# A change to a kernel

A Trainium2 kernel in raw Bass. Each change is traced through the code before it is run; then its result is given, and at the end why.

## The inputs

From the reference program:

~~~python
kernel_name = 'mk_rec_standalone_d1_rec_r8_4ff927'
_drawn_inputs = setup_inputs
def setup_inputs(seed: int=0):
    np.random.seed(seed)
    _w = jnp.asarray
    def _rec_inputs():
        import jax
        import jax.numpy as jnp
        _rk = jax.random.key(seed)
        r_feature_emb = -0.000611745 + 1.00059 * jax.random.normal(jax.random.fold_in(_rk, 1), (512, 39, 64), jnp.float32)
        return r_feature_emb
    r_feature_emb = _rec_inputs()
    def _L0_rec_setup():
        import jax, jax.numpy as jnp
        import numpy as np
        B, F, D = (1024, 39, 64)
        UNITS = [64, 64, 64]
        key = jax.random.key(seed)
        ks = jax.random.split(key, 16)
        inp = {'feature_emb': jax.random.normal(ks[0], (B, F, D), dtype=jnp.float32)}
        for i in range(3):
            inp[f'gw{i + 1}'] = jax.random.normal(ks[1 + i], (D, D), dtype=jnp.float32) * (1.0 / np.sqrt(D))
            inp[f'gb{i + 1}'] = jnp.zeros((D,), dtype=jnp.float32)
        m_prev = F
        for i, u in enumerate(UNITS):
            fan_in = F * m_prev
            inp[f'cw{i + 1}'] = jax.random.normal(ks[5 + i], (u, F, m_prev), dtype=jnp.float32) * (1.0 / np.sqrt(fan_in))
            inp[f'cb{i + 1}'] = jnp.zeros((u,), dtype=jnp.float32)
            m_prev = u
        inp['fcW'] = jax.random.normal(ks[9], (1, sum(UNITS)), dtype=jnp.float32) * (1.0 / np.sqrt(sum(UNITS)))
        inp['fcb'] = jnp.zeros((1,), dtype=jnp.float32)
        return inp
    _L0_rec_all = _L0_rec_setup()
    _L0_rec_in = {k: v for k, v in _L0_rec_all.items() if k in ('gw1', 'gb1', 'gw2', 'gb2', 'gw3', 'gb3', 'cw1', 'cb1', 'cw2', 'cb2', 'cw3', 'cb3', 'fcW', 'fcb')}
    del _L0_rec_all
    return {'r_feature_emb': r_feature_emb, 'L0_rec_gw1': _L0_rec_in['gw1'], 'L0_rec_gb1': _L0_rec_in['gb1'], 'L0_rec_gw2': _L0_rec_in['gw2'], 'L0_rec_gb2': _L0_rec_in['gb2'], 'L0_rec_gw3': _L0_rec_in['gw3'], 'L0_rec_gb3': _L0_rec_in['gb3'], 'L0_rec_cw1': _L0_rec_in['cw1'], 'L0_rec_cb1': _L0_rec_in['cb1'], 'L0_rec_cw2': _L0_rec_in['cw2'], 'L0_rec_cb2': _L0_rec_in['cb2'], 'L0_rec_cw3': _L0_rec_in['cw3'], 'L0_rec_cb3': _L0_rec_in['cb3'], 'L0_rec_fcW': _L0_rec_in['fcW'], 'L0_rec_fcb': _L0_rec_in['fcb']}
def setup_inputs(seed=0):
    import zlib
    import numpy as np
    out = dict(_drawn_inputs(seed))
    spreads = {'L0_rec_gb1': (0.0, 0.1),
     'L0_rec_gb2': (0.0, 0.1),
     'L0_rec_gb3': (0.0, 0.1),
     'L0_rec_cb1': (0.0, 0.1),
     'L0_rec_cb2': (0.0, 0.1),
     'L0_rec_cb3': (0.0, 0.1)}
    factors = {}
    for name, (base, spread) in spreads.items():
        noise = np.random.default_rng([zlib.crc32(name.encode()), seed]).standard_normal(out[name].shape)
        drawn = base * np.exp(spread * noise) if base else spread * noise
        out[name] = jnp.asarray(drawn.astype(out[name].dtype))
    for name, factor in factors.items():
        out[name] = (out[name] * factor).astype(out[name].dtype)
    return out
~~~

## The kernel

This version passes the check below.

~~~python
from contextlib import ExitStack
import numpy as np
import concourse.bass as bass
from concourse import mybir
F32 = mybir.dt.float32
F32R = mybir.dt.float32r
ALU = mybir.AluOpType
ACT = mybir.ActivationFunctionType
AX_X = mybir.AxisListType.X
B, F, D = 512, 39, 64
O = 64
SIDE_B = 8
N = SIDE_B * D
PAIRS = B // (2 * SIDE_B)
U1, V1 = 6, 20
J1, I1 = -(-F // V1), -(-F // U1)
GROUPS = ((0, 4), (4, 3))
GROUP = 4
U2, V2 = 8, 16
J2, I2 = -(-F // U2), O // V2
K1, K2 = U1 * V1, U2 * V2
REST = 64
KH = REST + F
POOL_TILES = 2
UNITS1, UNITS2 = len(GROUPS) * J1, J2
ORDER = [(1, 0), (1, 1), (2, 0), (1, 2), (2, 1), (2, 2), (1, 3), (2, 3), (2, 4)]
UNITS = len(ORDER)
T_X2 = 1
T_G = 2
T_H = 3
T_X1 = UNITS - 1
T_SPREAD = 0
T_W3 = (0, 3)
T_LAST1 = ORDER.index((1, UNITS1 - 1))
SEL = J1 * K1 + J2 * K2 + I2 * K2
QUARTERS = 4
QB = SIDE_B // QUARTERS
SPREADS = 2 * I2
BUFS = 3
assert UNITS % BUFS == 0 and UNITS1 + UNITS2 == UNITS
def tiles_of(layer, number):
    if layer == 2:
        return number, 0, I2
    group, j = divmod(number, J1)
    return j, *GROUPS[group]
class Step:
    def __init__(self, n, static, trip=0):
        self.n, self.static, self.trip = n, static, trip
        self.has1 = static < PAIRS
        self.has2 = static >= 1
        self.has_h = 1 <= static < PAIRS - 1
        self.slots = [t for t, (layer, _) in enumerate(ORDER) if (layer == 1 and self.has1) or (layer == 2 and self.has2)]
        self.before = 0 if static == 0 else (n - 1) * UNITS + UNITS1
        self.before_static = 0 if static == 0 else (static - 1) * UNITS + UNITS1
    def unit(self, t):
        k = self.slots.index(t)
        return (*ORDER[t], self.before + k, self.before_static + k)
def side_ahead(step, following, t, sides):
    units, side = divmod(sides, 2)
    k = step.slots.index(t) + units
    if k < len(step.slots):
        return step, step.unit(step.slots[k]), side
    if following is None:
        return None
    return following, following.unit(following.slots[k - len(step.slots)]), side
def steps_of(eng, run, last=PAIRS):
    first = 2
    for n in range(first):
        run(Step(n, n), Step(n + 1, n + 1))
    trips = (PAIRS - 1 - first) // BUFS
    with eng.Fori(0, trips) as trip:
        for k in range(BUFS):
            n = first + k
            run(Step(trip * BUFS + n, n, trip), Step(trip * BUFS + n + 1, n + 1, trip))
    for n in range(first + trips * BUFS, last + 1):
        run(Step(n, n), Step(n + 1, n + 1) if n < last else None)
def wait(eng, sem, value):
    if not isinstance(value, int) or value > 0:
        eng.wait_ge(sem, value)
def cin_kernel(nc, x0t, x0h, gw, c1_in, c2_in, cw3, cols, rows, sel_in, out):
    with ExitStack() as ctx:
        def sb(name, shape, dt=F32):
            return ctx.enter_context(nc.sbuf_tensor(name, shape, dt))
        def sem(name):
            return ctx.enter_context(nc.semaphore(name))
        x0t_sb = sb("x0t_sb", [D + 1, BUFS, 2 * SIDE_B * F])
        x0rep = sb("x0rep", [K1, BUFS, GROUP, 2 * N])
        gw_sb = sb("gw_sb", [D + 1, 3 * D])
        c1 = sb("c1", [K1, J1, I1, O])
        c2 = sb("c2", [K2, J2, I2, O])
        w3 = sb("w3", [KH, 2 * O])
        w3t = sb("w3t", [O, F])
        cols_sb = sb("cols_sb", [128, 8])
        rows_sb = sb("rows_sb", [2, 2 * O + 1])
        sel_raw = sb("sel_raw", [128, SEL + O])
        sel = sb("sel", [128, SEL], F32R)
        hsplit = sb("hsplit", [128, BUFS, 2, 2, N], F32R)
        h3 = sb("h3", [KH, BUFS, N])
        x1split = sb("x1split", [128, 2, N], F32R)
        x1rep = sb("x1rep", [K2, 2, I2, N])
        hpool = sb("hpool", [K2, BUFS, N])
        prod = sb("prod", [128, BUFS, 2, I2, N])
        g_sb = sb("g_sb", [128, N])
        x2g = sb("x2g", [128, N])
        x1sum = sb("x1sum", [128, PAIRS * SIDE_B])
        ysum = sb("ysum", [128, PAIRS * SIDE_B])
        x1tot = sb("x1tot", [128, PAIRS * SIDE_B])
        cb1d = sb("cb1d", [128, 1])
        const_row = sb("const_row", [2, O])
        const_y = sb("const_y", [2, 2])
        y_sb = sb("y_sb", [2, PAIRS * SIDE_B])
        ps = ctx.enter_context(nc.psum_tensor("ps", [128, 8, N], F32))
        acc1, acc2, misc, g_bank = ps[:, 3, :], ps[:, 4, :], (ps[:, 5, :], ps[:, 6, :], ps[:, 7, :]), ps[:, 7, :]
        cb1, cb2, fc2 = cols_sb[:, 0:1], cols_sb[:, 1:2], cols_sb[:, 2:3]
        fc1_sides, one_sides = cols_sb[:, 3:5], cols_sb[:, 5:7]
        sel1 = sel[:, 0:J1 * K1].rearrange("k (j p) -> k j p", j=J1)
        sel2 = sel[:, J1 * K1:J1 * K1 + J2 * K2].rearrange("k (j p) -> k j p", j=J2)
        fc3, ident = cols_sb[0:O, 7:8], sel_raw[0:O, SEL:SEL + O]
        sel_x = sel[:, J1 * K1 + J2 * K2:].rearrange("k (i p) -> k i p", i=I2)
        gw_in = sem("gw_in")
        sel_in_1 = sem("sel_in_1")
        sel_in_2 = sem("sel_in_2")
        c1_loaded = sem("c1_loaded")
        constants_in = sem("constants_in")
        w3_in = sem("w3_in")
        x0t_in = [sem(f"x0t_in{k}") for k in range(BUFS)]
        x0rep_in = [sem(f"x0rep_in{k}") for k in range(BUFS)]
        zeros_first = sem("zeros_first")
        zeros_rest = sem("zeros_rest")
        sel_done = sem("sel_done")
        w3_flat = sem("w3_flat")
        w3_flat_copied = sem("w3_flat_copied")
        w3_turned = sem("w3_turned")
        w3_done = sem("w3_done")
        h_made = sem("h_made")
        h_head = sem("h_head")
        h_rest = sem("h_rest")
        spread = sem("spread")
        hpool_copied = sem("hpool_copied")
        multiplied = sem("multiplied")
        pool_multiplied = sem("pool_multiplied")
        contracted = sem("contracted")
        x1_head = sem("x1_head")
        x1_rest = sem("x1_rest")
        x1_spread = sem("x1_spread")
        x1_copied = sem("x1_copied")
        g_made = sem("g_made")
        g_copied = sem("g_copied")
        x2_taken = sem("x2_taken")
        sums_done = sem("sums_done")
        tables_loaded = sem("tables_loaded")
        const_steps = sem("const_steps")
        prep = sem("prep")
        y_made = sem("y_made")
        y_done = sem("y_done")
        y_out = sem("y_out")
        def rep_bank(u, side):
            return ps[:, (2 * u + side) % BUFS, :]
        first_banks = ((*misc, acc2), (*misc, acc1))
        w3_bank = misc[0]
        def acc1_of(step):
            return acc1 if step.static else acc2
        def x0_group(eng, step, number, side):
            group, j = divmod(number, J1)
            g = len(GROUPS) * step.static + group
            if j == 0:
                eng.wait_ge(x0rep_in[g % BUFS], (step.trip * len(GROUPS) + g // BUFS + 1) * (16 * U1))
            return x0rep[:, g % BUFS, 0:GROUPS[group][1], side * N:(side + 1) * N]
        block = ctx.enter_context(nc.Block())
        @block.sync
        def _(sp):
            def unit_number(n, t):
                return t if isinstance(n, int) and n == 0 else (n - 1) * UNITS + UNITS1 + t
            def load_x0t(m, buf, reused):
                if reused:
                    sp.wait_ge(h_made, (m - BUFS + 1) * QUARTERS)
                sp.dma_start(x0t_sb[:, buf, :], x0t[:, bass.ds(m * (2 * SIDE_B * F), 2 * SIDE_B * F)]).then_inc(x0t_in[buf], 16)
            def load_group(m, group, buf, last_reader):
                if last_reader is not None:
                    sp.wait_ge(multiplied, 2 * (last_reader + 1))
                    sp.wait_ge(pool_multiplied, last_reader + 1)
                i0, tiles = GROUPS[group]
                for u in range(U1):
                    rows_ = x0h.rearrange("(i u) n -> u i n", u=U1)[u, i0:i0 + tiles, bass.ds(m * (2 * N), 2 * N)]
                    sp.dma_start(x0rep[u * V1:(u + 1) * V1, buf, 0:tiles, :],
                                 rows_.unsqueeze(0).to_broadcast([V1, tiles, 2 * N])).then_inc(x0rep_in[buf], 16)
            def load_pair(m, static):
                load_x0t(m, static % BUFS, static >= BUFS)
                if static == 2:
                    before0, before1 = unit_number(0, UNITS1 - 1), unit_number(1, 1)
                else:
                    before0, before1 = unit_number(m - 2, T_LAST1), unit_number(m - 1, 1)
                load_group(m, 0, 2 * static % BUFS, before0)
                load_group(m, 1, (2 * static + 1) % BUFS, before1)
            sp.dma_start(gw_sb[:, :], gw[:, :]).then_inc(gw_in, 16)
            load_x0t(0, 0, False)
            load_x0t(1, 1, False)
            first = J1 * K1
            sp.dma_start(sel_raw[:, 0:first], sel_in[:, 0:first]).then_inc(sel_in_1, 16)
            load_group(0, 0, 0, None)
            sp.dma_start(c1[:, :, :, :].rearrange("p j i o -> p (j i o)"), c1_in[:, :]).then_inc(c1_loaded, 16)
            sp.dma_start(cols_sb[:, :], cols[:, :]).then_inc(constants_in, 16)
            sp.dma_start(sel_raw[:, first:], sel_in[:, first:]).then_inc(sel_in_2, 16)
            sp.dma_start(c2[:, :, :, :].rearrange("p j i o -> p (j i o)"), c2_in[:, :]).then_inc(constants_in, 16)
            sp.dma_start(rows_sb[:, :], rows[:, :]).then_inc(constants_in, 16)
            sp.dma_start(x1rep[0:O, :, :, :].rearrange("p s i n -> p (s i n)")[:, 0:F * O], cw3[:, :]).then_inc(w3_in, 16)
            load_group(0, 1, 1, None)
            load_group(1, 0, 2, None)
            load_group(1, 1, 0, unit_number(0, 1))
            load_pair(2, 2)
            trips = (PAIRS - 3) // BUFS
            with sp.Fori(0, trips) as trip:
                for k in range(BUFS):
                    load_pair(trip * BUFS + 3 + k, 3 + k)
            for m in range(3 + trips * BUFS, PAIRS):
                load_pair(m, m)
            sp.wait_ge(y_done, 1)
            sp.dma_start(out.rearrange("(n s b) o -> s n (b o)", s=2, b=SIDE_B),
                         y_sb[:, :].rearrange("s (n b) -> s n b", b=SIDE_B)).then_inc(y_out, 16)
            sp.wait_ge(y_out, 16)
        @block.tensor
        def _(pe):
            def make_h(q, bank, buf, uses):
                if q == 0:
                    pe.wait_ge(x0t_in[buf], uses * 16)
                for b in range(QB):
                    for side in range(2):
                        row = side * SIDE_B + q * QB + b
                        last = nc.tensor.matmul(bank[side * REST:side * REST + F, b * 3 * D:(b + 1) * 3 * D],
                                                x0t_sb[:, buf, row * F:(row + 1) * F], gw_sb[:, :], start=True, stop=True)
                last.then_inc(h_made, 1)
            def spread_h(step, unit, side):
                layer, number, u, us = unit
                pair_static = step.static if layer == 1 else step.static - 1
                if layer == 1 and number == 0 and side == 0:
                    pe.wait_ge(h_rest, (step.n + 1) * QUARTERS)
                wait(pe, multiplied, 2 * u + side - BUFS + 1)
                j, k = tiles_of(layer, number)[0], (K1, K2)[layer - 1]
                lhs = (sel1, sel2)[layer - 1][0:KH, j, :]
                nc.tensor.matmul(rep_bank(us, side)[0:k, :], lhs, hsplit[0:KH, pair_static % BUFS, side, layer - 1, :],
                                 start=True, stop=True).then_inc(spread, 1)
            def spread_x1(k):
                side, i = divmod(k, I2)
                nc.tensor.matmul(misc[k % 3][:, :], sel_x[:, i, :], x1split[:, side, :], start=True, stop=True).then_inc(x1_spread, 1)
            def before_spread_x1(k, step):
                n = step.n
                if k >= 3:
                    pe.wait_ge(x1_copied, (n - 1) * SPREADS + k - 2)
                elif k == 2:
                    wait(pe, g_copied, n - 1)
                elif step.static < PAIRS:
                    pe.wait_ge(h_rest, n * QUARTERS + QUARTERS - 1 + k)
                else:
                    pe.wait_ge(x1_copied, (n - 1) * SPREADS)
            def contract(step, t, between):
                layer, number, u, us = step.unit(t)
                j, i0, tiles = tiles_of(layer, number)
                acc, c, k, units = (acc1_of(step), c1, K1, UNITS1) if layer == 1 else (acc2, c2, K2, UNITS2)
                if number == 0:
                    if layer == 1:
                        wait(pe, x1_rest, step.n if step.static >= 2 else 0)
                    else:
                        wait(pe, x2_taken, step.n - 1)
                pe.wait_ge(multiplied, 2 * (u + 1))
                for i in range(tiles):
                    if i == tiles - POOL_TILES:
                        pe.wait_ge(pool_multiplied, u + 1)
                    for side in range(2):
                        last = nc.tensor.matmul(acc[side * O:(side + 1) * O, :], c[:, j, i0 + i, :], prod[0:k, us % BUFS, side, i, :],
                                                start=(number == 0 and i == 0), stop=(number == units - 1 and i == tiles - 1))
                    if i == tiles - 1:
                        last.then_inc(contracted, 1)
                    if between:
                        between(i)
            def make_w3(t):
                if t == T_W3[0]:
                    pe.wait_ge(w3_in, 16)
                    pe.wait_ge(constants_in, 48)
                    cw3_rows = x1rep[0:O, :, :, :].rearrange("p s i n -> p (s i n)")
                    pe.wait_ge(h_rest, QUARTERS + 1)
                    for h in range(F):
                        last = nc.tensor.matmul(w3_bank[0:O, h:h + 1], cw3_rows[:, h * O:(h + 1) * O], fc3, start=True, stop=True)
                    last.then_inc(w3_flat, 1)
                elif t == T_W3[1]:
                    pe.wait_ge(w3_flat_copied, 1)
                    pe.wait_ge(sel_in_2, 16)
                    pe.wait_ge(sel_done, 2)
                    for side in range(2):
                        last = nc.tensor.matmul(w3_bank[side * REST:side * REST + F, O:2 * O], w3t[:, :], ident, start=True, stop=True)
                    last.then_inc(w3_turned, 1)
            def run(step, following):
                n = step.n
                def spread_two(i):
                    if i == 0:
                        pe.wait_ge(x1_rest, n)
                        if step.static == 1:
                            pe.wait_ge(w3_done, 1)
                    for k in (2 * i, 2 * i + 1):
                        before_spread_x1(k, step)
                        spread_x1(k)
                def spread_ahead(t):
                    for sides in (BUFS, BUFS + 1):
                        found = side_ahead(step, following, t, sides)
                        if found:
                            spread_h(*found)
                for t in range(UNITS):
                    present = t in step.slots
                    if present:
                        spread_ahead(t)
                    if t == T_G and step.has2:
                        pe.wait_ge(x1_copied, n * SPREADS)
                        nc.tensor.matmul(g_bank, w3[:, :], h3[0:KH, (step.static - 1) % BUFS, :],
                                         start=True, stop=True).then_inc(g_made, 1)
                    if T_H <= t < T_H + QUARTERS and step.has_h:
                        q = t - T_H
                        if q < 2:
                            wait(pe, x1_copied, n * SPREADS)
                        else:
                            pe.wait_ge(h_rest, (n + 1) * QUARTERS + q - 1)
                        m = step.static + 1
                        make_h(q, misc[q % 2], m % BUFS, step.trip + m // BUFS + 1)
                    spreads, between = t == T_SPREAD and step.has2, step.static >= 2
                    if present:
                        contract(step, t, spread_two if spreads and between else None)
                    if spreads and not (present and between):
                        for i in range(I2):
                            spread_two(i)
                    if step.static == 0:
                        make_w3(t)
            pe.wait_ge(gw_in, 16)
            for q in range(QUARTERS):
                make_h(q, first_banks[0][q], 0, 1)
            def second_pair(q):
                if q < len(misc):
                    pe.wait_ge(h_rest, q + 1)
                make_h(q, first_banks[1][q], 1, 1)
            second_pair(0)
            pe.wait_ge(sel_done, 1)
            first = Step(0, 0)
            for side in range(BUFS):
                spread_h(first, first.unit(side // 2), side % 2)
            for q in range(1, QUARTERS):
                second_pair(q)
            pe.wait_ge(c1_loaded, 16)
            steps_of(pe, run)
            pe.wait_ge(sums_done, 1)
            nc.tensor.matmul(misc[1][0:2, 0:PAIRS * SIDE_B], one_sides, ysum[:, :], start=True, stop=False)
            nc.tensor.matmul(misc[1][0:2, 0:PAIRS * SIDE_B], fc1_sides, x1tot[:, :], start=False, stop=True).then_inc(y_made, 1)
        @block.scalar
        def _(act):
            def heads(q, bank, m, buf):
                act.wait_ge(h_made, m * QUARTERS + q + 1)
                cut = slice(q * QB * D, (q + 1) * QB * D)
                for side in range(2):
                    rows_ = slice(side * REST, side * REST + F)
                    src = bank[rows_, 0:QB * 3 * D].rearrange("h (b l e) -> h b l e", b=QB, l=3)
                    dst = hsplit[rows_, buf, side, :, cut].rearrange("h l (b e) -> h b l e", b=QB)
                    nc.scalar.copy(dst, src[:, :, 0:2, :])
                    last = nc.scalar.copy(h3[rows_, buf, cut].rearrange("h (b e) -> h b e", b=QB), src[:, :, 2, :])
                last.then_inc(h_head, 1)
            def copy_for_pool(step, unit):
                layer, number, u, us = unit
                k = (K1, K2)[layer - 1]
                act.wait_ge(spread, 2 * (u + 1))
                wait(act, pool_multiplied, u - BUFS + 1)
                nc.scalar.copy(hpool[0:k, us % BUFS, :], rep_bank(us, 1)[0:k, :]).then_inc(hpool_copied, 1)
            def run(step, following):
                n = step.n
                for t in range(UNITS):
                    if t in step.slots:
                        found = side_ahead(step, following, t, BUFS)
                        if found:
                            copy_for_pool(*found[0:2])
                    if t == T_G and step.has2:
                        act.wait_ge(g_made, n)
                        wait(act, x2_taken, n - 1)
                        nc.scalar.activation(g_sb[:, :], g_bank, ACT.Identity, bias=fc2).then_inc(g_copied, 1)
                    if T_H <= t < T_H + QUARTERS and step.has_h:
                        heads(t - T_H, misc[(t - T_H) % 2], n + 1, (step.static + 1) % BUFS)
                    if t == T_LAST1 and step.has1:
                        act.wait_ge(contracted, step.unit(T_LAST1)[2] + 1)
                        for side in range(2):
                            half = slice(side * O, (side + 1) * O)
                            last = nc.scalar.activation(x1split[half, side, :], acc1_of(step)[half, :], ACT.Identity, bias=cb1[half, :])
                        last.then_inc(x1_head, 1)
                    if t == T_SPREAD and step.has2:
                        if step.static == 1:
                            act.wait_ge(w3_flat, 1)
                        for k in range(SPREADS):
                            side, i = divmod(k, I2)
                            act.wait_ge(x1_spread, (n - 1) * SPREADS + k + 1)
                            nc.scalar.copy(x1rep[:, side, i, :], misc[k % 3][:, :]).then_inc(x1_copied, 1)
            act.wait_ge(zeros_first, 1)
            nc.scalar.copy(x2g[0:1, 0:1], w3[0:1, 0:1]).then_inc(tables_loaded, 1)
            act.wait_ge(zeros_first, 3)
            for q in range(QUARTERS):
                heads(q, first_banks[0][q], 0, 0)
            act.wait_ge(zeros_rest, 2)
            heads(0, first_banks[1][0], 1, 1)
            first = Step(0, 0)
            copy_for_pool(first, first.unit(0))
            for q in range(1, QUARTERS):
                heads(q, first_banks[1][q], 1, 1)
            act.wait_ge(constants_in, 48)
            steps_of(act, run)
        @block.vector
        def _(dve):
            def rests(q, bank, m, buf):
                dve.wait_ge(h_head, m * QUARTERS + q + 1)
                cut = slice(q * QB * D, (q + 1) * QB * D)
                for side in range(2):
                    here, there = slice(side * REST, side * REST + F), slice((1 - side) * REST, (1 - side) * REST + F)
                    src = bank[here, 0:QB * 3 * D].rearrange("h (b l e) -> h b l e", b=QB, l=3)
                    head = hsplit[here, buf, side, :, cut].bitcast(F32).rearrange("h l (b e) -> h b l e", b=QB)
                    rest = hsplit[there, buf, side, :, cut].rearrange("h l (b e) -> h b l e", b=QB)
                    last = nc.vector.tensor_tensor(out=rest, in0=src[:, :, 0:2, :], in1=head, op=ALU.subtract)
                last.then_inc(h_rest, 1)
            def multiply(step, t):
                layer, number, u, us = step.unit(t)
                j, i0, tiles = tiles_of(layer, number)
                k = (K1, K2)[layer - 1]
                if number == 0 and layer == 2:
                    dve.wait_ge(x1_copied, step.n * SPREADS)
                wait(dve, contracted, u - BUFS + 1)
                for side in range(2):
                    own = tiles - side * POOL_TILES
                    dve.wait_ge(spread, 2 * u + side + 1)
                    if layer == 1:
                        x = x0_group(dve, step, number, side)[:, 0:own, :]
                    else:
                        x = x1rep[:, side, 0:own, :]
                    if side == 1:
                        dve.wait_ge(hpool_copied, u + 1)
                    h = rep_bank(us, side)[0:k, :].unsqueeze(1).to_broadcast([k, own, N])
                    nc.vector.tensor_tensor(out=prod[0:k, us % BUFS, side, 0:own, :], in0=h, in1=x, op=ALU.mult).then_inc(multiplied, 1)
            def by_row(ap):
                return ap.rearrange("p (b e) -> p b e", e=D)
            def take_x1(step):
                n, acc = step.n, acc1_of(step)
                dve.wait_ge(x1_head, n + 1)
                nc.vector.tensor_reduce(x1sum[:, bass.ds(n * SIDE_B, SIDE_B)], by_row(acc), AX_X, ALU.add)
                for side in range(2):
                    here, there = slice(side * O, (side + 1) * O), slice((1 - side) * O, (2 - side) * O)
                    last = nc.vector.scalar_tensor_tensor(out=x1split[there, side, :], in0=acc[here, :], scalar=cb1[here, :],
                                                          in1=x1split[here, side, :].bitcast(F32), op0=ALU.add, op1=ALU.subtract)
                last.then_inc(x1_rest, 1)
            def take_x2(m, end_of_units):
                dve.wait_ge(contracted, end_of_units)
                dve.wait_ge(g_copied, m + 1)
                nc.vector.scalar_tensor_tensor(out=x2g[:, :], in0=acc2[:, :], scalar=cb2, in1=g_sb[:, :],
                                               op0=ALU.add, op1=ALU.mult).then_inc(x2_taken, 1)
                dve.wait_ge(x2_taken, m + 1)
                nc.vector.tensor_reduce(ysum[:, bass.ds(m * SIDE_B, SIDE_B)], by_row(x2g[:, :]), AX_X, ALU.add).then_inc(prep, 1)
            def first_extras(t):
                if t == 0:
                    dve.wait_ge(zeros_rest, 2)
                    for q in range(2):
                        rests(q, first_banks[1][q], 1, 1)
                if t == 1:
                    for q in range(2, QUARTERS):
                        rests(q, first_banks[1][q], 1, 1)
                    dve.wait_ge(sel_in_2, 16)
                    nc.vector.tensor_copy(sel[:, J1 * K1:], sel_raw[:, J1 * K1:SEL]).then_inc(sel_done, 1)
                if t == T_W3[1]:
                    dve.wait_ge(w3_flat, 1)
                    nc.vector.tensor_copy(w3t[:, :], w3_bank[0:O, 0:F]).then_inc(w3_flat_copied, 1)
                if t == T_LAST1:
                    dve.wait_ge(constants_in, 48)
                    nc.vector.tensor_tensor(out=const_row[:, :], in0=rows_sb[:, 0:O], in1=rows_sb[:, O:2 * O], op=ALU.mult).then_inc(const_steps, 1)
                    dve.wait_ge(const_steps, 1)
                    nc.vector.tensor_reduce(const_y[:, 0:1], const_row[:, :], AX_X, ALU.add).then_inc(const_steps, 1)
                    dve.wait_ge(const_steps, 2)
                    nc.vector.tensor_scalar(const_y[:, 1:2], const_y[:, 0:1], float(D), rows_sb[:, 2 * O:2 * O + 1],
                                            ALU.mult, ALU.add).then_inc(const_steps, 1)
                    nc.vector.tensor_scalar(cb1d[:, :], cb1, float(D), None, ALU.mult).then_inc(const_steps, 1)
            def run(step, following):
                for t in range(UNITS):
                    if t in step.slots:
                        multiply(step, t)
                    if step.static == 0:
                        first_extras(t)
                    if step.static == 1 and t == T_SPREAD:
                        dve.wait_ge(w3_turned, 1)
                        for side in range(2):
                            rows_ = slice(side * REST, side * REST + F)
                            last = nc.vector.tensor_copy(w3[rows_, side * O:(side + 1) * O], w3_bank[rows_, O:2 * O])
                        last.then_inc(w3_done, 1)
                        take_x1(Step(0, 0))
                    if t == T_X2 and step.static >= 2:
                        take_x2(step.n - 2, step.before)
                    if T_H < t <= T_H + QUARTERS and step.has_h:
                        rests(t - 1 - T_H, misc[(t - 1 - T_H) % 2], step.n + 1, (step.static + 1) % BUFS)
                    if t == T_X1 and step.has1 and step.static:
                        take_x1(step)
            nc.vector.memset(w3[:, :], 0.0).then_inc(zeros_first, 1)
            nc.vector.memset(hsplit[:, 0, :, :, :].rearrange("p s l n -> p (s l n)").bitcast(F32), 0.0).then_inc(zeros_first, 1)
            nc.vector.memset(h3[:, 0, :], 0.0).then_inc(zeros_first, 1)
            dve.wait_ge(sel_in_1, 16)
            nc.vector.tensor_copy(sel[:, 0:J1 * K1], sel_raw[:, 0:J1 * K1]).then_inc(sel_done, 1)
            dve.wait_ge(zeros_first, 3)
            for q in range(QUARTERS):
                rests(q, first_banks[0][q], 0, 0)
            steps_of(dve, run)
            last_step = Step(PAIRS, PAIRS)
            take_x2(PAIRS - 1, last_step.before + UNITS2)
            dve.wait_ge(const_steps, 4)
            dve.wait_ge(x1_rest, PAIRS)
            nc.vector.tensor_scalar(x1tot[:, :], x1sum[:, :], cb1d[:, :], None, ALU.add).then_inc(prep, 1)
            dve.wait_ge(prep, PAIRS + 1)
            nc.vector.tensor_copy(const_row[:, 0:1], const_y[:, 1:2]).then_inc(sums_done, 1)
            dve.wait_ge(y_made, 1)
            dve.wait_ge(sums_done, 1)
            nc.vector.tensor_scalar(y_sb[:, :], misc[1][0:2, 0:PAIRS * SIDE_B], const_row[:, 0:1], None, ALU.add).then_inc(y_done, 1)
        @block.gpsimd
        def _(pool):
            nc.gpsimd.memset(hsplit[:, 1:BUFS, :, :, :].rearrange("p k s l n -> p (k s l n)").bitcast(F32), 0.0).then_inc(zeros_rest, 1)
            nc.gpsimd.memset(h3[:, 1:BUFS, :].rearrange("p k n -> p (k n)"), 0.0).then_inc(zeros_rest, 1)
            def run(step, following):
                for t in step.slots:
                    layer, number, u, us = step.unit(t)
                    j, i0, tiles = tiles_of(layer, number)
                    k = (K1, K2)[layer - 1]
                    if layer == 1:
                        x = x0_group(pool, step, number, 1)
                    else:
                        if number == 0:
                            pool.wait_ge(x1_copied, step.n * SPREADS)
                        x = x1rep[:, 1, :, :]
                    wait(pool, contracted, u - BUFS + 1)
                    pool.wait_ge(hpool_copied, u + 1)
                    h = hpool[0:k, us % BUFS, :].unsqueeze(1).to_broadcast([k, POOL_TILES, N])
                    nc.gpsimd.tensor_tensor(out=prod[0:k, us % BUFS, 1, tiles - POOL_TILES:tiles, :], in0=h,
                                            in1=x[:, tiles - POOL_TILES:tiles, :], op=ALU.mult).then_inc(pool_multiplied, 1)
            steps_of(pool, run)
def kernel(**inputs):
    import concourse.bacc as bacc
    from concourse.bass_utils import run_bass_kernel_spmd
    p = {k: np.asarray(v) for k, v in inputs.items()}
    x0, fc = p["r_feature_emb"], p["L0_rec_fcW"]
    gw = np.concatenate([np.concatenate([p[f"L0_rec_gw{l}"], p[f"L0_rec_gb{l}"][None]], 0) for l in (1, 2, 3)], 1)
    w = p["L0_rec_cw1"].transpose(1, 2, 0)
    c1 = np.zeros((J1 * V1, I1 * U1, O), np.float32)
    c1[:F, :F] = w
    c1 = c1.reshape(J1, V1, I1, U1, O).transpose(3, 1, 0, 2, 4).reshape(K1, -1)
    x0h = np.zeros((I1 * U1, B * D), np.float32)
    x0h[:F] = x0.transpose(1, 0, 2).reshape(F, -1)
    c2 = np.zeros((J2 * U2, I2, V2, O), np.float32)
    c2[:F] = p["L0_rec_cw2"].transpose(1, 2, 0).reshape(F, I2, V2, O)
    c2 = c2.reshape(J2, U2, I2, V2, O).transpose(1, 3, 0, 2, 4).reshape(K2, -1)
    cols = np.zeros((128, 8), np.float32)
    cols[:O, 7] = fc[0, 2 * O:]
    for side in range(2):
        half = slice(side * O, (side + 1) * O)
        cols[half, 0], cols[half, 1], cols[half, 2] = p["L0_rec_cb1"], p["L0_rec_cb2"], fc[0, O:2 * O]
        cols[half, 3 + side], cols[half, 5 + side] = fc[0, :O], 1.0
    rows = np.stack([np.concatenate([fc[0, 2 * O:], p["L0_rec_cb3"], p["L0_rec_fcb"]])] * 2)
    sel1, sel2, sel_x = (np.zeros((128, n, k), np.float32) for n, k in ((J1, K1), (J2, K2), (I2, K2)))
    for h in range(F):
        for row in (h, REST + h):
            sel1[row, h // V1, h % V1::V1] = 1.0
            sel2[row, h // U2, (h % U2) * V2:(h % U2 + 1) * V2] = 1.0
    for m in range(O):
        for row in (m, REST + m):
            sel_x[row, m // V2, m % V2::V2] = 1.0
    sel = np.concatenate([a.reshape(128, -1) for a in (sel1, sel2, sel_x)] + [np.eye(128, O, dtype=np.float32)], 1)
    x0t = np.ones((D + 1, B * F), np.float32)
    x0t[:D] = x0.transpose(2, 0, 1).reshape(D, -1)
    arrays = {
        "x0t": x0t, "x0h": x0h, "gw": gw, "c1": c1,
        "c2": c2, "cw3": p["L0_rec_cw3"].reshape(O, -1), "cols": cols, "rows": rows, "sel": sel,
    }
    arrays = {k: np.ascontiguousarray(v) for k, v in arrays.items()}
    nc = bacc.Bacc("TRN2", target_bir_lowering=False, num_devices=1)
    args = [nc.dram_tensor(f"{k}_dram", a.shape, mybir.dt.from_np(a.dtype), kind="ExternalInput").ap() for k, a in arrays.items()]
    y = nc.dram_tensor("y_dram", (B, 1), F32, kind="ExternalOutput").ap()
    cin_kernel(nc, *args, y)
    result = run_bass_kernel_spmd(nc, [{f"{k}_dram": a for k, a in arrays.items()}], core_ids=[0])
    return result.results[0]["y_dram"]
~~~

## The check

Each version is built for the chip and then run in the instruction-level simulator with its race detector on. The run must end, and the outputs must be finite and agree with the reference within bounds. A version can fail by a data race, a semaphore race, a deadlock, NaN or inf, wrong values, a read of memory that it has not written, or a refusal by the build. The simulator fills memory that was never written with NaN and refuses most reads of bytes that still belong to an earlier tile.

## Change 1, to the kernel above

~~~diff
--- before.py
+++ after.py
@@ -1,4 +1,5 @@
 from contextlib import ExitStack
+from functools import partial
 import numpy as np
 import concourse.bass as bass
 from concourse import mybir
@@ -49,6 +50,8 @@
         self.has1 = static < PAIRS
         self.has2 = static >= 1
         self.has_h = 1 <= static < PAIRS - 1
+        self.spreads_before = 1 <= static < PAIRS
+        self.spreads_own = static == PAIRS - 1
         self.slots = [t for t, (layer, _) in enumerate(ORDER) if (layer == 1 and self.has1) or (layer == 2 and self.has2)]
         self.before = 0 if static == 0 else (n - 1) * UNITS + UNITS1
         self.before_static = 0 if static == 0 else (static - 1) * UNITS + UNITS1
@@ -150,7 +153,7 @@
         sums_done = sem("sums_done")
         tables_loaded = sem("tables_loaded")
         const_steps = sem("const_steps")
-        prep = sem("prep")
+        ysum_done = sem("ysum_done")
         y_made = sem("y_made")
         y_done = sem("y_done")
         y_out = sem("y_out")
@@ -160,6 +163,8 @@
         w3_bank = misc[0]
         def acc1_of(step):
             return acc1 if step.static else acc2
+        def acc2_of(step):
+            return acc2 if step.static < PAIRS else acc1
         def x0_group(eng, step, number, side):
             group, j = divmod(number, J1)
             g = len(GROUPS) * step.static + group
@@ -242,25 +247,24 @@
             def spread_x1(k):
                 side, i = divmod(k, I2)
                 nc.tensor.matmul(misc[k % 3][:, :], sel_x[:, i, :], x1split[:, side, :], start=True, stop=True).then_inc(x1_spread, 1)
-            def before_spread_x1(k, step):
-                n = step.n
+            def before_spread_x1(k, own, n):
                 if k >= 3:
                     pe.wait_ge(x1_copied, (n - 1) * SPREADS + k - 2)
                 elif k == 2:
                     wait(pe, g_copied, n - 1)
-                elif step.static < PAIRS:
+                elif not own:
                     pe.wait_ge(h_rest, n * QUARTERS + QUARTERS - 1 + k)
                 else:
                     pe.wait_ge(x1_copied, (n - 1) * SPREADS)
             def contract(step, t, between):
                 layer, number, u, us = step.unit(t)
                 j, i0, tiles = tiles_of(layer, number)
-                acc, c, k, units = (acc1_of(step), c1, K1, UNITS1) if layer == 1 else (acc2, c2, K2, UNITS2)
+                acc, c, k, units = (acc1_of(step), c1, K1, UNITS1) if layer == 1 else (acc2_of(step), c2, K2, UNITS2)
                 if number == 0:
                     if layer == 1:
                         wait(pe, x1_rest, step.n if step.static >= 2 else 0)
                     else:
-                        wait(pe, x2_taken, step.n - 1)
+                        wait(pe, x2_taken, step.n - 1 if step.static < PAIRS else 0)
                 pe.wait_ge(multiplied, 2 * (u + 1))
                 for i in range(tiles):
                     if i == tiles - POOL_TILES:
@@ -290,13 +294,13 @@
                     last.then_inc(w3_turned, 1)
             def run(step, following):
                 n = step.n
-                def spread_two(i):
+                def spread_two(n, own, i):
                     if i == 0:
                         pe.wait_ge(x1_rest, n)
                         if step.static == 1:
                             pe.wait_ge(w3_done, 1)
                     for k in (2 * i, 2 * i + 1):
-                        before_spread_x1(k, step)
+                        before_spread_x1(k, own, n)
                         spread_x1(k)
                 def spread_ahead(t):
                     for sides in (BUFS, BUFS + 1):
@@ -319,12 +323,14 @@
                             pe.wait_ge(h_rest, (n + 1) * QUARTERS + q - 1)
                         m = step.static + 1
                         make_h(q, misc[q % 2], m % BUFS, step.trip + m // BUFS + 1)
-                    spreads, between = t == T_SPREAD and step.has2, step.static >= 2
+                    spread_now = t == T_SPREAD and step.spreads_before
+                    behind = spread_now and step.static == 1
                     if present:
-                        contract(step, t, spread_two if spreads and between else None)
-                    if spreads and not (present and between):
+                        contract(step, t, partial(spread_two, n, False) if spread_now and not behind else
+                                 partial(spread_two, n + 1, True) if t == T_X1 and step.spreads_own else None)
+                    if behind:
                         for i in range(I2):
-                            spread_two(i)
+                            spread_two(n, False, i)
                     if step.static == 0:
                         make_w3(t)
             pe.wait_ge(gw_in, 16)
@@ -344,8 +350,9 @@
             pe.wait_ge(c1_loaded, 16)
             steps_of(pe, run)
             pe.wait_ge(sums_done, 1)
-            nc.tensor.matmul(misc[1][0:2, 0:PAIRS * SIDE_B], one_sides, ysum[:, :], start=True, stop=False)
-            nc.tensor.matmul(misc[1][0:2, 0:PAIRS * SIDE_B], fc1_sides, x1tot[:, :], start=False, stop=True).then_inc(y_made, 1)
+            nc.tensor.matmul(misc[1][0:2, 0:PAIRS * SIDE_B], fc1_sides, x1tot[:, :], start=True, stop=False)
+            pe.wait_ge(ysum_done, PAIRS)
+            nc.tensor.matmul(misc[1][0:2, 0:PAIRS * SIDE_B], one_sides, ysum[:, :], start=False, stop=True).then_inc(y_made, 1)
         @block.scalar
         def _(act):
             def heads(q, bank, m, buf):
@@ -364,6 +371,11 @@
                 act.wait_ge(spread, 2 * (u + 1))
                 wait(act, pool_multiplied, u - BUFS + 1)
                 nc.scalar.copy(hpool[0:k, us % BUFS, :], rep_bank(us, 1)[0:k, :]).then_inc(hpool_copied, 1)
+            def copy_x1(m):
+                for k in range(SPREADS):
+                    side, i = divmod(k, I2)
+                    act.wait_ge(x1_spread, m * SPREADS + k + 1)
+                    nc.scalar.copy(x1rep[:, side, i, :], misc[k % 3][:, :]).then_inc(x1_copied, 1)
             def run(step, following):
                 n = step.n
                 for t in range(UNITS):
@@ -383,13 +395,12 @@
                             half = slice(side * O, (side + 1) * O)
                             last = nc.scalar.activation(x1split[half, side, :], acc1_of(step)[half, :], ACT.Identity, bias=cb1[half, :])
                         last.then_inc(x1_head, 1)
-                    if t == T_SPREAD and step.has2:
+                    if t == T_SPREAD and step.spreads_before:
                         if step.static == 1:
                             act.wait_ge(w3_flat, 1)
-                        for k in range(SPREADS):
-                            side, i = divmod(k, I2)
-                            act.wait_ge(x1_spread, (n - 1) * SPREADS + k + 1)
-                            nc.scalar.copy(x1rep[:, side, i, :], misc[k % 3][:, :]).then_inc(x1_copied, 1)
+                        copy_x1(n - 1)
+                    if t == T_X1 and step.spreads_own:
+                        copy_x1(n)
             act.wait_ge(zeros_first, 1)
             nc.scalar.copy(x2g[0:1, 0:1], w3[0:1, 0:1]).then_inc(tables_loaded, 1)
             act.wait_ge(zeros_first, 3)
@@ -419,8 +430,6 @@
                 layer, number, u, us = step.unit(t)
                 j, i0, tiles = tiles_of(layer, number)
                 k = (K1, K2)[layer - 1]
-                if number == 0 and layer == 2:
-                    dve.wait_ge(x1_copied, step.n * SPREADS)
                 wait(dve, contracted, u - BUFS + 1)
                 for side in range(2):
                     own = tiles - side * POOL_TILES
@@ -428,6 +437,8 @@
                     if layer == 1:
                         x = x0_group(dve, step, number, side)[:, 0:own, :]
                     else:
+                        if number == 0:
+                            dve.wait_ge(x1_copied, step.n * SPREADS - (1 - side) * I2)
                         x = x1rep[:, side, 0:own, :]
                     if side == 1:
                         dve.wait_ge(hpool_copied, u + 1)
@@ -444,13 +455,13 @@
                     last = nc.vector.scalar_tensor_tensor(out=x1split[there, side, :], in0=acc[here, :], scalar=cb1[here, :],
                                                           in1=x1split[here, side, :].bitcast(F32), op0=ALU.add, op1=ALU.subtract)
                 last.then_inc(x1_rest, 1)
-            def take_x2(m, end_of_units):
+            def take_x2(m, acc, end_of_units):
                 dve.wait_ge(contracted, end_of_units)
                 dve.wait_ge(g_copied, m + 1)
-                nc.vector.scalar_tensor_tensor(out=x2g[:, :], in0=acc2[:, :], scalar=cb2, in1=g_sb[:, :],
+                nc.vector.scalar_tensor_tensor(out=x2g[:, :], in0=acc[:, :], scalar=cb2, in1=g_sb[:, :],
                                                op0=ALU.add, op1=ALU.mult).then_inc(x2_taken, 1)
                 dve.wait_ge(x2_taken, m + 1)
-                nc.vector.tensor_reduce(ysum[:, bass.ds(m * SIDE_B, SIDE_B)], by_row(x2g[:, :]), AX_X, ALU.add).then_inc(prep, 1)
+                nc.vector.tensor_reduce(ysum[:, bass.ds(m * SIDE_B, SIDE_B)], by_row(x2g[:, :]), AX_X, ALU.add).then_inc(ysum_done, 1)
             def first_extras(t):
                 if t == 0:
                     dve.wait_ge(zeros_rest, 2)
@@ -486,8 +497,8 @@
                             last = nc.vector.tensor_copy(w3[rows_, side * O:(side + 1) * O], w3_bank[rows_, O:2 * O])
                         last.then_inc(w3_done, 1)
                         take_x1(Step(0, 0))
-                    if t == T_X2 and step.static >= 2:
-                        take_x2(step.n - 2, step.before)
+                    if t == (T_X2 if step.has1 else T_G) and step.static >= 2:
+                        take_x2(step.n - 2, acc2, step.before)
                     if T_H < t <= T_H + QUARTERS and step.has_h:
                         rests(t - 1 - T_H, misc[(t - 1 - T_H) % 2], step.n + 1, (step.static + 1) % BUFS)
                     if t == T_X1 and step.has1 and step.static:
@@ -502,15 +513,12 @@
                 rests(q, first_banks[0][q], 0, 0)
             steps_of(dve, run)
             last_step = Step(PAIRS, PAIRS)
-            take_x2(PAIRS - 1, last_step.before + UNITS2)
             dve.wait_ge(const_steps, 4)
             dve.wait_ge(x1_rest, PAIRS)
-            nc.vector.tensor_scalar(x1tot[:, :], x1sum[:, :], cb1d[:, :], None, ALU.add).then_inc(prep, 1)
-            dve.wait_ge(prep, PAIRS + 1)
-            nc.vector.tensor_copy(const_row[:, 0:1], const_y[:, 1:2]).then_inc(sums_done, 1)
+            nc.vector.tensor_scalar(x1tot[:, :], x1sum[:, :], cb1d[:, :], None, ALU.add).then_inc(sums_done, 1)
+            take_x2(PAIRS - 1, acc2_of(last_step), last_step.before + UNITS2)
             dve.wait_ge(y_made, 1)
-            dve.wait_ge(sums_done, 1)
-            nc.vector.tensor_scalar(y_sb[:, :], misc[1][0:2, 0:PAIRS * SIDE_B], const_row[:, 0:1], None, ALU.add).then_inc(y_done, 1)
+            nc.vector.tensor_scalar(y_sb[:, :], misc[1][0:2, 0:PAIRS * SIDE_B], const_y[:, 1:2], None, ALU.add).then_inc(y_done, 1)
         @block.gpsimd
         def _(pool):
             nc.gpsimd.memset(hsplit[:, 1:BUFS, :, :, :].rearrange("p k s l n -> p (k s l n)").bitcast(F32), 0.0).then_inc(zeros_rest, 1)
~~~

### Trace

1. The diff, in order.
 - Import of `partial`.
 - Two `Step` flags: `spreads_before` (1 ≤ static < 32) and `spreads_own` (static == 31).
 - Semaphore `prep` becomes `ysum_done`.
 - `acc2_of` sends layer 2 of step 32 to bank 3 (`acc1`) instead of bank 4.
 - `before_spread_x1` takes `own, n`; `contract` uses `acc2_of` and drops the `x2_taken` wait in step 32.
 - `spread_two` takes `n, own`; pair 31's x1 spreads move from step 32 into step 31's contract at t = 8.
 - The tail matmuls into `misc[1]` swap order, with a `ysum_done` wait between them.
 - ACT gets `copy_x1`, also run at t = 8 of step 31.
 - DVE's `x1_copied` wait becomes one per side.
 - `take_x2` gets `acc`, and runs at t = 2 in step 32.
 - The DVE tail signals `sums_done` from `x1tot`, drops the copy to `const_row`, and reads `const_y[:, 1:2]` directly.

2. Constants. PAIRS = 32, J1 = 2, UNITS1 = 4, UNITS2 = 5, UNITS = 9, I2 = 4, SPREADS = 8. Slots t = 0..8 are (1,0) (1,1) (2,0) (1,2) (2,1) (2,2) (1,3) (2,3) (2,4). Step 32 has t = 2, 4, 5, 7, 8 only. Its first unit is 31*9+4 = 283, and step 31's t = 8 is unit 282. `Fori` uses statics 2..4 for n = 2..28; n = 29..32 are unrolled, so static 31 and 32 occur only as literals.

3. Spread counts. For n = 1..31 PE spreads at t = 0 and ACT runs `copy_x1(n - 1)`, waiting `m * SPREADS + k + 1` = (n-1)*8+k+1, as before. Through n = 31 that gives 248. Step 31 at t = 8 adds k = 0..7 on PE, and ACT `copy_x1(31)` waits 249..256. Step 32 adds none on either engine. The t = 8 unit is (2,4) with 4 tiles, so `between(i)` for i = 0..3 issues all eight. `partial(spread_two, n + 1, True)` called with i binds n = 32, own = True. Step 1 takes the `behind` branch with its `w3_done` wait, as before. The counts agree.

4. Do the early spreads overwrite a live misc bank (5, 6, 7)? k = 0, 1 wait `x1_copied` ≥ 31*8 = 248, so ACT has finished reading the previous spreads. Step 31 has no h (`has_h` needs static < 31), and the t = 0 spreads of step 31 already waited `h_rest` 127 and 128, the final total. k = 2 on bank 7 waits `g_copied` ≥ 31, which is the g copy of step 31's t = 2. k = 3 waits 249, so bank 5 has been copied, and so on up to k = 7 with 253, the copy of k = 4 on bank 6. Each bank is free when it is written.

5. Does ACT now overwrite `x1rep` while pair 30's products still read it? DVE's last read is unit 282, and PE's contract waits `multiplied` ≥ 566 before any tile, hence before k = 0. Pool's last read is side 1, tiles 2 and 3, overwritten by k = 6, 7. PE issues those at i = 3, after `pe.wait_ge(pool_multiplied, u + 1)` = 283 at i = 2. ACT copies only after `x1_spread`, so the order carries over. k = 4, 5 touch side 1 tiles 0, 1, read by DVE only (own = 2). This closes on that i = 2 wait.

6. `x1split` for pair 31: the ACT head is at t = 6 and the DVE rest is in `take_x1` at t = 8, bringing `x1_rest` to 32. `spread_two` waits `x1_rest` ≥ n = 32 at i = 0. Nothing writes `x1split` later.

7. Could step 31's t = 8 deadlock?
 - PE first issues `spread_ahead`: unit 283 side 1 (multiplied ≥ 565) and unit 284 side 0 (≥ 566). DVE reaches these with unit 282, whose spreads were issued earlier.
 - DVE then runs `take_x1`, needing `x1_head` 32 from ACT t = 6.
 - ACT at t = 8 first copies for pool unit 283: spread ≥ 568, just issued, and pool_multiplied ≥ 281. It then enters `copy_x1`.
 - Pool unit 282 needs hpool_copied 283, from ACT t = 7, and contracted 280.
 - PE's waits on x1_copied and pool_multiplied are all served by these. No cycle.

8. Step 32, t = 2. DVE's unit 283 waits contracted 281, spread 567, x1_copied 252, then spread 568, x1_copied 256, hpool_copied 284; all come from step 31. PE's spread_ahead waits multiplied 567 and 568, then g waits x1_copied 256 and writes bank 7, whose last spread (k = 5) has been copied. ACT copies for unit 284, then waits g_made 32 and x2_taken 31. DVE supplies x2_taken 31 through `take_x2(30, acc2, 283)`, waiting contracted 283 and g_copied 31, both from step 31. Steps 0..31 contribute 4+31*9 = 283 contractions. No wait looks forward.

9. Is bank 3 free when step 32's layer 2 begins with `start=True`? Its readers are ACT's x1 head and DVE's `take_x1` of step 31. PE passed `x1_rest` ≥ 32 in step 31's t = 8 spreads, and DVE waited `x1_head` before that. The reduce precedes the incrementing instruction on DVE's strict FIFO, with pipeline-flush spacing between them. Bank 4 is meanwhile read by `take_x2(30)`, and PE no longer writes it, so the dropped x2_taken wait protects nothing. Bank collisions are absent: PE uses 3, rep banks 0..2 and 7, while DVE reads 4 and the guarded rep banks.

10. The split `x1_copied` wait: side 0 waits n*8-4 = (n-1)*8+4. ACT copies k = 0..3 fill side 0 in FIFO order, and one engine alone increments, so 4 more means exactly those. Side 1 waits n*8. At n = 1 the values are 4 and 8. Pool keeps its own n*8 wait.

11. Final `take_x2(31, acc1, 288)`: contracted reaches 283+5 = 288, and g_copied 32 comes from ACT. The stt has one PSUM tensor input (bank 3) and SBUF `g_sb`, both at partition 0. `x2g` was last read by the m = 30 reduce. Later DVE multiplies feed the contractions behind 288, which orders the overwrite.

12. Tail. `x1tot` follows const_steps 4 and x1_rest 32; its completion gives `sums_done` 1, the only increment. PE's first matmul writes bank 6 with start=True. The last reader of that bank was copy k = 7, covered by PE's x1_copied 256 wait. The second matmul waits `ysum_done` 32: m = 0..30 in steps 2..32, plus m = 31, makes 32, all by DVE. It accumulates onto bits that the first one set, in the same bank and columns, with nothing between them in that bank. The sum is unchanged by the swap.

13. Does `const_y[:, 1:2]` have a completed writer? It is the third const step, and DVE waited const_steps ≥ 4. It is a [2,1] fp32 pointer scalar beside a [2,256] PSUM input, which is legal. `y_made` orders bank 6 for DVE. PE waits sums_done before DVE waits y_made, and DVE issues every ysum reduce first, so there is no cycle. No `prep` use remains among the printed lines.

14. Weighing: nothing found stays open. The riskiest new access is ACT's early overwrite of `x1rep` side 1 tiles 2 and 3 in step 31, closed by `pe.wait_ge(pool_multiplied, u + 1)` at i = 2 before spreads 6 and 7. Next is the reuse of bank 3, closed by `pe.wait_ge(x1_rest, n)` with n = 32. The forecast is that the version passes.

Verdict before the run: it passes the check (chance of passing: 94 in 100).

### Result

The version passed the check.

## Why change 1 passed

A near version deadlocked:

~~~text
DeadlockException: Deadlock detected!
simulate(): machine quiescent with 49 timeline(s) still parked — deadlock:
  core 0 I-2020: parked on SemWait { wait: SyncWait { sync_type: semaphore, id: 121, ant_name: Some("h_rest"), wait_mode: sem_ge_imm, wait_value: Some(131), wait_reg: None }, receive_overhead_ns: 29 }
  core 0 I-2877: parked on SemWait { wait: SyncWait { sync_type: semaphore, id: 129, ant_name: Some("x1_spread"), wait_mode: sem_ge_imm, wait_value: Some(249), wait_reg: None }, receive_overhead_ns: 8 }
[cut]
~~~

From that version to this one:

~~~diff
--- before.py
+++ after.py
@@ -248,10 +248,10 @@
                 side, i = divmod(k, I2)
                 nc.tensor.matmul(misc[k % 3][:, :], sel_x[:, i, :], x1split[:, side, :], start=True, stop=True).then_inc(x1_spread, 1)
-            def before_spread_x1(k, step, n):
+            def before_spread_x1(k, own, n):
                 if k >= 3:
                     pe.wait_ge(x1_copied, (n - 1) * SPREADS + k - 2)
                 elif k == 2:
                     wait(pe, g_copied, n - 1)
-                elif step.spreads_before:
+                elif not own:
                     pe.wait_ge(h_rest, n * QUARTERS + QUARTERS - 1 + k)
                 else:
@@ -295,5 +295,5 @@
             def run(step, following):
                 n = step.n
-                def spread_two(n, i):
+                def spread_two(n, own, i):
                     if i == 0:
                         pe.wait_ge(x1_rest, n)
@@ -301,5 +301,5 @@
                             pe.wait_ge(w3_done, 1)
                     for k in (2 * i, 2 * i + 1):
-                        before_spread_x1(k, step, n)
+                        before_spread_x1(k, own, n)
                         spread_x1(k)
                 def spread_ahead(t):
@@ -327,9 +327,9 @@
                     behind = spread_now and step.static == 1
                     if present:
-                        contract(step, t, partial(spread_two, n) if spread_now and not behind else
-                                 partial(spread_two, n + 1) if t == T_X1 and step.spreads_own else None)
+                        contract(step, t, partial(spread_two, n, False) if spread_now and not behind else
+                                 partial(spread_two, n + 1, True) if t == T_X1 and step.spreads_own else None)
                     if behind:
                         for i in range(I2):
-                            spread_two(n, i)
+                            spread_two(n, False, i)
                     if step.static == 0:
                         make_w3(t)
~~~

The easiest place to break is the guard on pair 31's first two x1 spreads, which PE now issues inside step 31 at t = 8. The code's rule is that a wait must not ask for more than its semaphore can ever reach. `h_rest` gains 4 per pair over 32 pairs, so it ends at 128. The line `elif not own:` keeps these spreads off the `h_rest` branch. With `partial(spread_two, n + 1, True)`, k = 0 and k = 1 take `pe.wait_ge(x1_copied, (n - 1) * SPREADS)` = 248, which ACT reaches in step 31's earlier copies.

The near version chose the branch by `step.spreads_before`, a property of the step. That flag is true for static 31, but n was passed as 32, so k = 0 waited for 32*4+3+0 = 131. The message shows I-2020 parked on `h_rest` 131, likely that PE wait, and I-2877 on `x1_spread` 249, likely ACT's first copy in `copy_x1(31)`.

The moved copies also overwrite `x1rep` while pair 30's last unit, 282, may still be reading it. PE's contract first waits `multiplied` 566. At i = 2 it waits `pool_multiplied` 283, before k = 6 and 7 release the tiles that Pool reads. Bank 3 is free for step 32 because PE passed `x1_rest` 32.

On a chip. No chip run of this version is shown, and a pass in the simulator leaves that open.

The trace in hindsight. The forecast was right. Step 4 decided it: own = True sends k = 0, 1 to `x1_copied` 248, and it records that `h_rest` ends at 128. It did not work out the 131 that the other branch would ask for. Steps 5 and 7 close the overwrite of `x1rep` and the cross-engine waits. Recounted: copies 249 to 256, multiplied 566, contracted 283 and 288, `x1_copied` 252 and 256, `ysum_done` 32; all agree. The pass settles, in the simulator only, that step 31's t = 8 does not deadlock and that bank 3 is reused without a reported race.

To carry over. When work moves into an earlier step but is called with the next step's number, recompute each semaphore guard with that number, and compare the awaited value with the total the semaphore can ever reach. A branch chosen by the enclosing step's flag may no longer fit.
